# A change to a kernel

A Trainium2 kernel in raw Bass. Each change is traced through the code before it is run; then its result is given, and at the end why.

## The inputs

From the reference program:

~~~python
kernel_name = 'mk_adaln_ffn_d1_seqx_r4_c95fc1'
~~~

The reference program's inputs, by name, type and shape:

~~~text
x: float32 [32, 64, 1024]
itok_B_8_3872: int32 [32]
L0_cond_log_dt: float32 [64]
L0_cond_C: float32 [64, 64, 2]
L0_cond_log_A_real: float32 [64, 64]
L0_cond_A_imag: float32 [64, 64]
L0_cond_D: float32 [64]
L0_ffn_gate_qweight: int32 [128, 2752]
L0_ffn_gate_scales: float16 [8, 2752]
L0_ffn_gate_zeros: int32 [8, 344]
L0_ffn_up_qweight: int32 [128, 2752]
L0_ffn_up_scales: float16 [8, 2752]
L0_ffn_up_zeros: int32 [8, 344]
L0_ffn_down_qweight: int32 [344, 1024]
L0_ffn_down_scales: float16 [22, 1024]
L0_ffn_down_zeros: int32 [22, 128]
~~~

## The kernel

This version passes the check below. Parts that the changes do not touch are left out, as marked.

~~~python
from contextlib import ExitStack
import numpy as np
import concourse.bass as bass
from concourse import mybir
F32 = mybir.dt.float32
F32R = mybir.dt.float32r
F16 = mybir.dt.float16
BF16 = mybir.dt.bfloat16
I32 = mybir.dt.int32
U16 = mybir.dt.uint16
ALU = mybir.AluOpType
ACT = mybir.ActivationFunctionType
P = 128
B, H, L = 32, 64, 1024
NS = 64
HID, INTER, PACK, GROUP = 1024, 2752, 8, 128
KT = L // P
HG = 4
NG = H // HG
HC = 16
CHUNKS = ((0, 8), (8, 8), (16, 16), (32, 16), (48, 16))
NCH = len(CHUNKS)
AHEAD = 2
TOK = B * H
HALF = TOK // 2
HALF_G = NG // 2
KPAD = L + P
TRING = 8
G = 8
NT = 22
TAIL = NT - 1
M_TAIL = INTER - TAIL * P
TILES = 2 * NT
NH = HID // P
ROWS = G * NT
LAG = 11
QRING = 4
TURN_AT, TURN_STEP = 181, 8
TINY = float(2.0 ** -60)
MAGIC = float(1.5 * 2 ** 23)
TWO_PI = 2 * np.pi
# ... lines 42 to 47 left out
PI_BELOW = float(np.nextafter(np.float32(np.pi), np.float32(0)))
C_B, C_A, C_LCOL = 0, 32, 64
C_OFFR, C_OFFR_T, C_OFFL, C_OFFL_T, C_NHPI = 72, 73, 74, 75, 76
C_N = 80
# ... lines 52 to 63 left out
def shift_table():
    p = np.arange(P)
    return (4 * np.stack([(P - 1 - p) % PACK, p % PACK], 1)).astype(np.int32)
class Count:
    def __init__(self, sem):
        self.sem, self.n = sem, 0
    def inc(self, ins):
        ins.then_inc(self.sem, 1)
        self.n += 1
    def value(self):
        return self.n
def is_tail(tau):
    return tau % NT == TAIL
def full_before(tau):
    return tau - tau // NT
def turns_before(n):
    return sum(TURN_AT + TURN_STEP * j < n for j in range(4))
def down_at(tau, hid):
    n = NH * tau + hid
    return n + turns_before(n)
def turn_at(hf, j):
    if hf == 0:
        return TURN_AT + TURN_STEP * j + 1 + j
    return NH * TILES + 4 + j
def load_at(m, tau):
    if m in ("g", "u"):
        return "gu".index(m) if tau == 0 else 2 * tau + full_before(tau) - 1 + "gu".index(m)
    ahead = 0 if tau + 1 == TILES else 1 if is_tail(tau + 1) else 2
    return 2 * tau + full_before(tau + 1) + 1 + ahead
def build_program(nc, x, itok, log_dt, C, log_A, A_imag, D, gq, gs, gz, uq, us, uz, dq, ds, dz,
                  ctab, stab, ident_in, out):
    kpad = nc.dram_tensor("kernel_padded", (H, KPAD), F32, kind="Internal").ap()
    rows_back = nc.dram_tensor("rows_backwards", (2, HID // PACK, INTER), I32, kind="Internal").ap()
    zscr = nc.dram_tensor("zeros_plus_one", (3, ROWS, P), BF16, kind="Internal").ap()
    with ExitStack() as ctx:
        def sb(name, shape, dt=F32):
            return ctx.enter_context(nc.sbuf_tensor(name, shape, dt))
        def sem(name):
            return ctx.enter_context(nc.semaphore(name))
        pair = [ctx.enter_context(nc.psum_tensor(f"pair{i}", [P, 2, 512], F32)) for i in range(4)]
        bank = [pair[i // 2][:, i % 2, :] for i in range(8)]
        xs = sb("xs", [P, 2, KT, HALF], F32R)
        ratio = sb("ratio", [P, 2, ROWS])
        s_down = sb("s_down", [P, ROWS])
        shifts = sb("shifts", [P, 2], I32)
        ident16 = sb("ident16", [P, P], F16)
        with ExitStack() as over:
            def sbo(name, shape, dt=F32):
                return over.enter_context(nc.sbuf_tensor(name, shape, dt))
            u_all = sbo("u_all", [P, NG, KT, P])
            toep = sbo("toep", [P, TRING, L])
            (e_r, e_l, th_r, th_l, turns, s_r, p_1, p_2) = (
                sbo(n, [P, HC, 32]) for n in ("e_r", "e_l", "th_r", "th_l", "turns", "s_r", "p_1", "p_2"))
            right, left = th_r, th_l
            k_sb = sbo("k_sb", [32, HC, 32])
            par = sbo("par", [P, 4, H])
            zero = sbo("zero", [H, P])
            ident = sbo("ident", [P, P])
            with ExitStack() as early:
                def sbe(name, shape, dt=F32):
                    return early.enter_context(nc.sbuf_tensor(name, shape, dt))
                logs = sbe("logs", [H, 1 + NS])
                exps = sbe("exps", [H, 1 + NS])
                power = sbe("power", [H, 1 + NS])
                power_i = sbe("power_i", [H, 1 + NS], I32)
                rest = sbe("rest", [H, 1 + NS])
                c_in = sbe("c_in", [H, NS, 2])
                ai_in = sbe("ai_in", [H, NS])
                dt, eA = exps[:, 0:1], exps[:, 1:1 + NS]
                (are, are_arg, aim, exp_are, half_aim, arg_s, arg_c, sn, cs, em1, t1, t2, t3, zr, zi, inv) = (
                    sbe(n, [H, NS]) for n in ("are", "are_arg", "aim", "exp_are", "half_aim", "arg_s", "arg_c", "sn",
                                              "cs", "em1", "t1", "t2", "t3", "zr", "zi", "inv"))
            y_nat = sbo("y_nat", [P, 2, KT, P])
            tab = sbo("tab", [P, C_N])
            lens_i = sbo("lens_i", [P, B], I32)
# ... lines 139 to 141 left out
            with ExitStack() as once:
                par_h = once.enter_context(nc.sbuf_tensor("par_h", [H, 4, 2, NS], F32))
# ... lines 144 to 150 left out
        with ExitStack() as half_2:
            y2 = half_2.enter_context(nc.sbuf_tensor("y2", [P, KT, HALF], F32))
        o16 = sb("o16", [P, NH, HALF], F16)
        x_fin = sb("x_fin", [P, 4, HID])
        acc = sb("acc", [P, NH, HALF])
        sil = sb("sil", [P, 2, 512])
        mid_h = sb("mid_h", [P, 2, HALF], F32R)
# ... lines 158 to 176 left out
        d_clear, rows_back_in = sem("d_clear"), sem("rows_back_in")
        u_turned, conv_mm, y_ready = sem("u_turned"), sem("conv_mm"), sem("y_ready")
        x1_cast, x1_split = sem("x1_cast"), sem("x1_split")
        rows_clear, rows_in, s_ready, s_turned = sem("rows_clear"), sem("rows_in"), sem("s_ready"), sem("s_turned")
        z_ready, z_stored, shifts_in, ident16_ready = (
            sem("z_ready"), sem("z_stored"), sem("shifts_in"), sem("ident16_ready"))
        turn_ps = bank[0:2]
        conv_ps = [bank[2:4], bank[4:6]]
        k_ps, par_ps = bank[6], bank[7]
        s_ps = bank[0:2]
        q_loaded = [sem(f"q_loaded{i}") for i in range(QRING)]
        q_shifted, centered = sem("q_shifted"), sem("centered")
        gate_mm, gate_scaled, up_mm, up_scaled = sem("gate_mm"), sem("gate_scaled"), sem("up_mm"), sem("up_scaled")
        mid_done, midh_done, midl_done = sem("mid_done"), sem("midh_done"), sem("midl_done")
        down_mm, down_taken = sem("down_mm"), sem("down_taken")
        x2_cast, x2_split = sem("x2_cast"), sem("x2_split")
        o16_done = [sem("o16_done0"), sem("o16_done1")]
        x_fin_in = [sem(f"x_fin_in{i}") for i in range(8)]
        out_ready, out_stored = sem("out_ready"), [sem(f"out_stored{i}") for i in range(4)]
        gate_ps, down_ps, up_ps = pair[0], [pair[1], pair[2]], pair[3]
        def x_rows(g):
            return bass.AP(x.tensor, g * (HG * L), [[H * L, B], [L, HG], [1, L]])
        def x_in(g):
            return u_all[:, g].rearrange("p c r -> p (c r)")
        def x_slot(hf, tt):
            if hf == 1 and tt >= 4:
                return q_in[tt - 4][:].rearrange("p g n -> p (g n)").bitcast(F32)
            return x_fin[:, tt % 4, :]
        block = ctx.enter_context(nc.Block())
        @block.sync
        def _(sp):
# ... lines 208 to 211 left out
            sp.dma_start(x_in(0), x_rows(0)).then_inc(x_loaded[0], 16)
            sp.dma_start(ident[:], ident_in).then_inc(ident_in_sb, 16)
            sp.dma_start(x_in(1), x_rows(1)).then_inc(x_loaded[1], 16)
            sp.dma_start(c_in[:], C).then_inc(c_loaded, 16)
# ... lines 216 to 222 left out
            def store_kernels(c):
                h0, n = CHUNKS[c]
                sp.wait_ge(k_sb_ready, c + 1)
                dst = bass.AP(kpad.tensor, h0 * KPAD, [[32, 32], [KPAD, n], [1, 32]])
                sp.dma_start(dst, k_sb[:, 0:n, :]).then_inc(k_stored, 16)
                sp.wait_ge(k_stored, 16 * (c + 1))
            def load_toeplitz(g):
                for hh in range(HG):
                    slot = HG * (g % 2) + hh
                    if g >= 2:
                        sp.wait_ge(conv_mm, (g - 2) * HG + hh + 1)
                    src = bass.AP(kpad.tensor, (g * HG + hh) * KPAD, [[1, P], [1, L]])
                    sp.dma_start(toep[:, slot, :], src).then_inc(t_loaded[slot], 16)
            def load_rows():
                sp.wait_ge(rows_clear, 2)
                for m, s in ((0, gs), (1, us)):
# ... lines 239 to 242 left out
                    sp.dma_start(s_rows[5 * G:6 * G, 0, 1, M_TAIL * m:M_TAIL * m + M_TAIL],
                                 bass.AP(s.tensor, TAIL * P, [[INTER, G], [1, M_TAIL]])).then_inc(rows_in, 16)
                sp.dma_start(s_rows[:, 2, 0, :], bass.AP(ds.tensor, 0, [[P, P], [1, P]])).then_inc(rows_in, 16)
                sp.dma_start(s_rows[0:ROWS - P, 2, 1, :],
                             bass.AP(ds.tensor, P * P, [[P, ROWS - P], [1, P]])).then_inc(rows_in, 16)
                zw, row = P // PACK, INTER // PACK
                for m, z in ((0, gz), (1, uz)):
# ... lines 250 to 253 left out
                    sp.dma_start(z_rows[5 * G:6 * G, 0, 1, zw // 2 * m:zw // 2 * m + zw // 2],
                                 bass.AP(z.tensor, TAIL * zw, [[row, G], [1, zw // 2]])).then_inc(rows_in, 16)
                sp.dma_start(z_rows[:, 2, 0, :], bass.AP(dz.tensor, 0, [[zw, P], [1, zw]])).then_inc(rows_in, 16)
                sp.dma_start(z_rows[0:ROWS - P, 2, 1, :],
# ... lines 258 to 265 left out
            def turn_rows(r):
                for e, q in ((0, gq), (1, uq)):
                    sp.dma_start(bass.AP(rows_back.tensor, (e * (HID // PACK) + 15 - r) * INTER,
                                         [[16 * INTER, G], [INTER // 2, 2], [1, INTER // 2]]),
                                 bass.AP(q.tensor, r * INTER, [[16 * INTER, G], [INTER // 2, 2], [1, INTER // 2]])
                                 ).then_inc(rows_back_in, 16)
            def load_weights(m, tau):
                nonlocal loads
                hf, t = divmod(tau, NT)
                slot = loads % QRING
                if loads >= QRING:
                    sp.wait_ge(centered, loads - QRING + 1)
                loads += 1
                rows = 16 * INTER
                if m == "d" and t == TAIL:
                    for part in range(2):
                        sp.dma_start(q_in[slot][M_TAIL * part:M_TAIL * part + M_TAIL].rearrange("p g n -> p (g n)"),
                                     bass.AP(dq.tensor, 16 * t * HID, [[HID, M_TAIL // PACK], [0, PACK], [1, HID]])
                                     ).then_inc(q_loaded[slot], 16)
                elif m == "d":
                    sp.dma_start(q_in[slot][:].rearrange("p g n -> p (g n)"),
                                 bass.AP(dq.tensor, 16 * t * HID, [[HID, P // PACK], [0, PACK], [1, HID]])
                                 ).then_inc(q_loaded[slot], 16)
                elif t == TAIL:
                    for e in range(2):
                        for g in range(G):
                            sp.dma_start(q_in[slot][:, g, M_TAIL * e:M_TAIL * e + M_TAIL],
                                         bass.AP(rows_back.tensor, e * (HID // PACK) * INTER + P * t + rows * g,
                                                 [[INTER, 16], [0, PACK], [1, M_TAIL]])
                                         ).then_inc(q_loaded[slot], 16)
                else:
                    e = "gu".index(m)
                    for g in range(G):
                        sp.dma_start(q_in[slot][:, g, :],
                                     bass.AP(rows_back.tensor, e * (HID // PACK) * INTER + P * t + rows * g,
                                             [[INTER, 16], [0, PACK], [1, P]])
                                     ).then_inc(q_loaded[slot], 16)
                sp.dma_start(z_in[slot][:].rearrange("p g n -> p (g n)"),
                             bass.AP(zscr.tensor, ("gud".index(m) * ROWS + G * t) * P, [[0, P], [1, G * P]])
                             ).then_inc(q_loaded[slot], 16)
            for g in range(NG - 2):
                if g % 4 == 2 and AHEAD + g // 4 < NCH:
                    store_kernels(AHEAD + g // 4)
                if g == NG - 4:
                    sp.wait_ge(k_mm, NCH)
                    sp.wait_ge(z_stored, 32)
                    sp.wait_ge(rows_back_in, 16 * 32)
                    load_weights("g", 0)
                    load_weights("u", 0)
                load_toeplitz(g + 2)
                if g < 8:
                    for r in (2 * g, 2 * g + 1):
                        turn_rows(r)
                if g == 5:
                    sp.wait_ge(z_ready, 1)
                    for part, n in ((0, P), (1, ROWS - P)):
                        sp.dma_start(zscr[:, P * part:P * part + n, :].rearrange("m r n -> r m n"),
                                     z_one[0:n, :, part, :]).then_inc(z_stored, 16)
            def load_x(hf, tt):
                sp.dma_start(x_slot(hf, tt), x_rows(hf * HALF_G + tt)).then_inc(x_fin_in[tt if hf else tt % 4], 16)
            def store_out(hf, tt):
                dst = bass.AP(out.tensor, (hf * HALF_G + tt) * (HG * L), [[H * L, B], [L, HG], [1, L]])
                sp.dma_start(dst, x_slot(hf, tt)).then_inc(out_stored[tt % 4], 16)
            sp.wait_ge(y_ready, 2 * NG)
            sp.wait_ge(x1_split, HALF_G)
            for tau in range(TILES):
                if tau + 1 < TILES:
                    load_weights("g", tau + 1)
                    if not is_tail(tau + 1):
                        load_weights("u", tau + 1)
                load_weights("d", tau)
                if tau == NT + 1:
                    sp.wait_ge(x2_split, KT)
                    for tt in range(4):
                        load_x(0, tt)
                if NT + 3 <= tau < NT + 7:
                    for tt in range(2 * (tau - NT - 3), 2 * (tau - NT - 3) + 2):
                        if tt % 2 == 0:
                            sp.wait_ge(out_ready, tt // 2 + 1)
                        else:
                            sp.wait_ge(down_taken, turn_at(0, tt // 2) + 1)
                        store_out(0, tt)
                        if 2 <= tt < 6:
                            sp.wait_ge(out_stored[tt - 2], 16)
                            load_x(0, tt + 2)
            for tt in range(4):
                sp.wait_ge(out_stored[tt], 16 * 2)
            for tt in range(4):
                load_x(1, tt)
            sp.wait_ge(centered, loads)
            for tt in range(4, HALF_G):
                load_x(1, tt)
            for tt in range(HALF_G):
                if tt % 2 == 0:
                    sp.wait_ge(out_ready, 4 + tt // 2 + 1)
                else:
                    sp.wait_ge(down_taken, turn_at(1, tt // 2) + 1)
                store_out(1, tt)
            for tt in range(4):
                sp.wait_ge(out_stored[tt], 16 * 4)
        @block.gpsimd
        def _(pool):
            pool.memset(d_row[:], 0.0).then_inc(d_clear, 1)
            pool.memset(zero[:], 0.0).then_inc(const_ready, 1)
            pool.memset(s_rows[:], 1.0).then_inc(rows_clear, 1)
            pool.memset(z_rows[:], 0).then_inc(rows_clear, 1)
            pool.wait_ge(const_ready, 1)
            pool.dma_start(kpad[:, L:KPAD], zero[:]).then_inc(zero_stored, 16)
            for g in range(HALF_G):
                pool.wait_ge(x1_cast, g + 1)
                here = slice(P * g, P * g + P)
                pool.tensor_tensor(xs[:, 1, :, here], y_nat[:, g % 2], xs[:, 0, :, here].bitcast(F32), ALU.subtract
                                   ).then_inc(x1_split, 1)
            def split_mid(tau):
                n = M_TAIL if is_tail(tau) else P
                pool.wait_ge(mid_done, tau + 1)
                if tau >= 2:
                    pool.wait_ge(down_mm, down_at(tau - 2, NH - 1) + 1)
                whole = sil[0:n].rearrange("p a b -> p (a b)")
                pool.tensor_copy(mid_h[0:n, tau % 2], whole).then_inc(midh_done, 1)
                pool.wait_ge(midh_done, tau + 1)
                low = mid_h[M_TAIL:P, tau % 2] if is_tail(tau) else mid_l[:, tau % 2]
                pool.tensor_tensor(low, whole, mid_h[0:n, tau % 2].bitcast(F32), ALU.subtract).then_inc(midl_done, 1)
                if is_tail(tau):
                    pool.wait_ge(midl_done, tau + 1)
            def split_x2(kt):
                pool.wait_ge(x2_cast, kt + 1)
                pool.tensor_tensor(xs[:, 1, kt, :], y2[:, kt, :], xs[:, 0, kt, :].bitcast(F32), ALU.subtract
                                   ).then_inc(x2_split, 1)
            def cast_out(hid):
                pool.wait_ge(x2_split, KT)
                pool.wait_ge(down_taken, down_at(TAIL, hid) + 1)
                pool.tensor_copy(o16[:, hid, :], acc[:, hid, :]).then_inc(o16_done[0], 1)
            for tau in range(TILES):
                if tau == TAIL:
                    for kt in range(4):
                        split_x2(kt)
                split_mid(tau)
                if tau == TAIL:
                    for kt in range(4, KT):
                        split_x2(kt)
                    for hid in range(3):
                        cast_out(hid)
                if tau == NT:
                    for hid in range(3, NH):
                        cast_out(hid)
        @block.scalar
        def _(act):
            act.wait_ge(ident_in_sb, 16)
            act.copy(ident16[:], ident[:]).then_inc(ident16_ready, 1)
            def functions_first(i):
                act.wait_ge(f_args, i + 1)
                if i == 0:
                    act.activation(exp_are[:], are_arg[:], ACT.Exp).then_inc(f_done, 1)
                elif i == 1:
                    act.activation(sn[:], arg_s[:], ACT.Sin).then_inc(f_done, 1)
                else:
                    act.activation(cs[:], arg_c[:], ACT.Sin).then_inc(f_done, 1)
            def functions_right(c):
                n = CHUNKS[c][1]
                act.wait_ge(f_args, c * 5 + 4)
                act.activation(e_r[:, 0:n], e_r[:, 0:n], ACT.Exp).then_inc(f_done, 1)
                act.wait_ge(f_args, c * 5 + 5)
                act.activation(e_l[:, 0:n], e_l[:, 0:n], ACT.Exp).then_inc(f_done, 1)
                act.wait_ge(f_args, c * 5 + 6)
                act.activation(s_r[:, 0:n], s_r[:, 0:n], ACT.Sin).then_inc(f_done, 1)
            def functions_left(c):
                n = CHUNKS[c][1]
                act.wait_ge(f_args, c * 5 + 7)
                act.activation(p_1[:, 0:n], p_1[:, 0:n], ACT.Sin).then_inc(f_done, 1)
                act.wait_ge(f_args, c * 5 + 8)
                act.activation(p_2[:, 0:n], p_2[:, 0:n], ACT.Sin, bias=tab[:, C_NHPI:C_NHPI + 1]).then_inc(f_done, 1)
            def take_turned(g):
                for k in range(2):
                    act.wait_ge(u_turned, 2 * g + k + 1)
                    act.copy(u_all[:, g, 4 * k:4 * k + 4, :].rearrange("p c (h b) -> p c h b", h=HG),
                             turn_ps[k].rearrange("p (c b h) -> p c h b", c=4, h=HG)).then_inc(u_all_ready, 1)
# ... lines 443 to 455 left out
            for g in range(NG):
                for c in (AHEAD + g // 4,):
# ... lines 458 to 461 left out
                    if g < HALF_G:
                        act.wait_ge(y_ready, 2 * g + 2)
                        act.copy(xs[:, 0, :, P * g:P * g + P], y_nat[:, g % 2]).then_inc(x1_cast, 1)
            def scale_gate(tau, g):
                hf, t = divmod(tau, NT)
                for tb in range(2):
                    act.wait_ge(gate_mm, 2 * (G * tau + g) + tb + 1)
                    act.activation(gate_ps[:, tb, :], gate_ps[:, tb, :], ACT.Copy,
                                   scale=ratio[:, 0, G * t + g:G * t + g + 1]).then_inc(gate_scaled, 1)
            def take_gate(tau):
                hf, t = divmod(tau, NT)
                if tau:
                    act.wait_ge(midl_done, tau)
                n, to = (M_TAIL, P - M_TAIL) if t == TAIL else (P, 0)
                for tb in range(2):
                    act.wait_ge(gate_mm, 2 * (G * tau + G - 1) + tb + 1)
                    act.activation(sil[to:to + n, tb, :], gate_ps[0:n, tb, :], ACT.Silu,
                                   scale=ratio[0:n, 0, G * t + G - 1:G * t + G]).then_inc(gate_scaled, 1)
            def scale_up(tau, g):
                hf, t = divmod(tau, NT)
                for tb in range(2):
                    act.wait_ge(up_mm, 2 * (G * full_before(tau) + g) + tb + 1)
                    act.activation(up_ps[:, tb, :], up_ps[:, tb, :], ACT.Copy,
                                   scale=ratio[:, 1, G * t + g:G * t + g + 1]).then_inc(up_scaled, 1)
            for tau in range(TILES):
                for g in range(G):
                    if g < G - 1:
                        scale_gate(tau, g)
                    else:
                        take_gate(tau)
                    if tau == TAIL:
                        act.copy(xs[:, 0, g, :], y2[:, g, :]).then_inc(x2_cast, 1)
                    if g < G - 1 and not is_tail(tau):
                        scale_up(tau, g)
            for hid in range(NH):
                act.wait_ge(down_taken, down_at(TILES - 1, hid) + 1)
                act.copy(o16[:, hid, :], acc[:, hid, :]).then_inc(o16_done[1], 1)
        @block.vector
        def _(dve):
            step = Count(dve_step)
            def do(*steps):
                for ins in steps:
                    step.inc(ins)
                dve.wait_ge(dve_step, step.value())
            def col(i):
                return tab[:, i:i + 1]
            dve.wait_ge(logs_in, 32)
            def times(out_, a_, b_):
                return dve.tensor_tensor(out_, a_, b_, ALU.mult)
            def fma(out_, a_, c, b_):
                return dve.scalar_tensor_tensor(out=out_, in0=a_, scalar=c, in1=b_, op0=ALU.mult, op1=ALU.add)
            def series(p, r):
                yield dve.tensor_scalar(p, r, 1 / 5040.0, None, ALU.mult)
                for c in (1 / 720.0, 1 / 120.0, 1 / 24.0, 1 / 6.0, 0.5, 1.0):
                    yield dve.scalar_tensor_tensor(out=p, in0=p, scalar=c, in1=r, op0=ALU.add, op1=ALU.mult)
# ... lines 517 to 576 left out
            def wide(v, c):
                h0, n = CHUNKS[c]
                return bass.AP(par[:].tensor, h0 + v * H, [[4 * H, P], [1, n], [0, 32]])
            def exponents(c0, c):
                return bass.AP(tab[:].tensor, c0, [[C_N, P], [0, CHUNKS[c][1]], [1, 32]])
            def arguments(c):
                n = CHUNKS[c][1]
                if c:
                    dve.wait_ge(lr_ready, c)
                    dve.wait_ge(k_mm, c)
                dve.tensor_tensor(e_r[:, 0:n], wide(0, c), exponents(C_B, c), ALU.mult).then_inc(f_args, 1)
                dve.tensor_tensor(e_l[:, 0:n], wide(0, c), exponents(C_A, c), ALU.mult).then_inc(f_args, 1)
                dve.tensor_tensor(th_r[:, 0:n], wide(1, c), exponents(C_B, c), ALU.mult)
                do(dve.tensor_tensor(th_l[:, 0:n], wide(1, c), exponents(C_A, c), ALU.mult))
            def reduce(arg, th, tu, off, off_t):
                do(dve.tensor_scalar(tu, th, 1 / TWO_PI, col(off_t), ALU.mult, ALU.add))
                do(dve.tensor_scalar(tu, tu, MAGIC, MAGIC, ALU.add, ALU.subtract))
                do(fma(arg, tu, -PI1, th))
                do(fma(arg, tu, -PI2, arg))
                do(fma(arg, tu, -PI3, arg))
                do(dve.tensor_scalar(arg, arg, col(off), PI_BELOW, ALU.add, ALU.min))
            def reduce_right(c):
                n = CHUNKS[c][1]
                reduce(s_r[:, 0:n], th_r[:, 0:n], turns[:, 0:n], C_OFFR, C_OFFR_T)
                dve.tensor_scalar(s_r[:, 0:n], s_r[:, 0:n], -PI_BELOW, None, ALU.max).then_inc(f_args, 1)
            def reduce_left(c):
                n = CHUNKS[c][1]
                a, b = p_1[:, 0:n], p_2[:, 0:n]
                reduce(a, th_l[:, 0:n], turns[:, 0:n], C_OFFL, C_OFFL_T)
                do(dve.tensor_scalar(a, a, -PI_BELOW, None, ALU.max))
                do(dve.scalar_tensor_tensor(out=b, in0=a, scalar=-1.0, in1=a, op0=ALU.mult, op1=ALU.max))
                dve.sem_inc(f_args, 2)
            def combine(c):
                n = CHUNKS[c][1]
                a, b = p_1[:, 0:n], p_2[:, 0:n]
                dve.wait_ge(f_done, c * 5 + 8)
                dve.tensor_tensor(right[:, 0:n], e_r[:, 0:n], s_r[:, 0:n], ALU.mult)
                do(dve.tensor_tensor(a, a, wide(2, c), ALU.mult))
                do(dve.tensor_tensor(b, b, wide(3, c), ALU.mult))
                do(dve.tensor_tensor(a, a, b, ALU.subtract))
                dve.tensor_tensor(left[:, 0:n], a, e_l[:, 0:n], ALU.mult).then_inc(lr_ready, 1)
            def take_kernel(c):
                h0, n = CHUNKS[c]
                dve.wait_ge(k_mm, c + 1)
                if c > 0:
                    dve.wait_ge(k_stored, c * 16)
                do(dve.tensor_copy(k_sb[:, 0:n], k_ps[0:32, 0:32 * n].rearrange("p (h b) -> p h b", h=n)))
                d_piece = bass.AP(d_row[:].tensor, h0, [[H, 32], [1, n], [1, 1]])
                dve.tensor_tensor(k_sb[:, 0:n, 31:32], k_sb[:, 0:n, 31:32], d_piece, ALU.add).then_inc(k_sb_ready, 1)
            def take_conv(g):
                if 2 <= g < HALF_G:
                    dve.wait_ge(x1_split, g - 1)
                for k in range(2):
                    here = 0 if g < HALF_G else P * (g - HALF_G)
# ... lines 631 to 637 left out
            def unpack_rows():
# ... lines 639 to 648 left out
                dve.tensor_copy(s_full[:, 2], s_rows[:, 2]).then_inc(s_ready, 1)
                dve.tensor_tensor(s_full[:, 0:2], s_rows[:, 0:2], s_none[:], ALU.add).then_inc(s_ready, 1)
            def take_scales():
                dve.wait_ge(s_turned, 1)
# ... lines 653 to 661 left out
            def shift_weights(m):
                nonlocal loads
                slot = loads % QRING
                dve.wait_ge(q_loaded[slot], q_due[slot])
                loads += 1
                dve.tensor_scalar(q_in[slot][:], q_in[slot][:], shifts[:, m == "d":1 + (m == "d")], 15,
                                  ALU.logical_shift_right, ALU.bitwise_and).then_inc(q_shifted, 1)
            q_due = [0] * QRING
            def shift(m, tau):
                parts = (1 if m == "d" else G) * (1 + is_tail(tau)) + 1
                q_due[loads % QRING] += 16 * parts
                shift_weights(m)
            def center(m, tau):
                slot = (loads - 1) % QRING
                if tau >= 2 and m == "g":
                    dve.wait_ge(gate_mm, 2 * G * (tau - 1))
                if tau >= 2 and m == "u":
                    dve.wait_ge(up_mm, 2 * G * full_before(tau - 1))
                if tau >= 2 and m == "d":
                    dve.wait_ge(down_mm, down_at(tau - 2, NH - 1) + 1)
                dve.wait_ge(q_shifted, loads)
                to, q, z = w[m][tau % 2][:], q_in[slot][:], z_in[slot][:]
                if m == "d":
                    q, z = q.rearrange("p g n -> p (g n)"), z.rearrange("p g n -> p (g n)")
                dve.tensor_tensor(to, q, z, ALU.subtract).then_inc(centered, 1)
            def multiply(tau):
                hf, t = divmod(tau, NT)
                dve.wait_ge(gate_scaled, 2 * G * (tau + 1))
                if t == TAIL:
                    n0 = P - M_TAIL
                    dve.scalar_tensor_tensor(out=sil[0:M_TAIL], in0=gate_ps[n0:P],
                                             scalar=ratio[n0:P, 0, G * t + G - 1:G * t + G], in1=sil[n0:P],
                                             op0=ALU.mult, op1=ALU.mult).then_inc(mid_done, 1)
                else:
                    dve.wait_ge(up_mm, 2 * G * (full_before(tau) + 1))
                    dve.scalar_tensor_tensor(out=sil[:], in0=up_ps[:], scalar=ratio[:, 1, G * t + G - 1:G * t + G],
                                             in1=sil[:], op0=ALU.mult, op1=ALU.mult).then_inc(mid_done, 1)
            def take_down(tau, hid):
                hf, t = divmod(tau, NT)
                at = down_at(tau, hid)
                ps = down_ps[at % 2][:].rearrange("p a b -> p (a b)")
                scale = s_down[:, NH * t + hid:NH * t + hid + 1]
                dve.wait_ge(down_mm, at + 1)
                if t == 0:
                    if hf == 1:
                        dve.wait_ge(o16_done[0], hid + 1)
                    dve.tensor_scalar(acc[:, hid, :], ps, scale, None, ALU.mult).then_inc(down_taken, 1)
                else:
                    dve.wait_ge(down_taken, down_at(tau - 1, hid) + 1)
                    dve.scalar_tensor_tensor(out=acc[:, hid, :], in0=ps, scalar=scale, in1=acc[:, hid, :],
                                             op0=ALU.mult, op1=ALU.add).then_inc(down_taken, 1)
            def finish(hf, j):
                at = turn_at(hf, j)
                dve.wait_ge(down_mm, at + 1)
                for i in range(2):
                    tt = 2 * j + i
                    dve.wait_ge(x_fin_in[tt if hf else tt % 4], 48 if hf and tt < 4 else 16 if hf else 16 * (tt // 4 + 1))
                    to = x_slot(hf, tt)
                    dve.tensor_tensor(to, down_ps[at % 2][:, i, :].bitcast(F16), to, ALU.add
                                      ).then_inc(out_ready if i == 0 else down_taken, 1)
            dve.wait_ge(tab_in, 16)
            arguments(0)
            reduce_right(0)
            reduce_left(0)
            combine(0)
            dve.wait_ge(lens_in, 16)
            do(dve.tensor_copy(lens[:], lens_i[:]))
# ... lines 729 to 756 left out
                    center("gu"[g - 13], 0)
            for tau in range(TILES):
                for g in range(G):
                    if g == 0 and tau:
                        multiply(tau - 1)
                    n = G * tau + g - LAG
                    if n >= 0:
                        take_down(n // NH, n % NH)
                    if TURN_AT <= n < TURN_AT + 4 * TURN_STEP and (n - TURN_AT) % TURN_STEP == 0:
                        finish(0, (n - TURN_AT) // TURN_STEP)
                    if tau + 1 < TILES:
                        if g == 1:
                            shift("g", tau + 1)
                        if g == 2:
                            center("g", tau + 1)
                        if not is_tail(tau + 1):
                            if g == 3:
                                shift("u", tau + 1)
                            if g == 4:
                                center("u", tau + 1)
                    if g == 5:
                        shift("d", tau)
                    if g == 6:
                        center("d", tau)
            multiply(TILES - 1)
            for n in range(G * TILES - LAG, G * TILES):
                take_down(n // NH, n % NH)
            for j in range(4):
                finish(1, j)
        @block.tensor
        def _(pe):
            pe.wait_ge(ident_in_sb, 16)
            def turn(g):
                for k in range(2):
                    if k == 0:
                        pe.wait_ge(x_loaded[g], 16)
                    if g:
                        pe.wait_ge(u_all_ready, 2 * g + k - 1)
                    for c in range(4 * k, 4 * k + 4):
                        mm = pe.transpose(turn_ps[k][:, P * (c % 4):P * (c % 4) + P], x_in(g)[:, P * c:P * c + P],
                                          ident[:])
                    mm.then_inc(u_turned, 1)
            for g in range(8):
                turn(g)
            pe.wait_ge(par_ready, 8)
            for v in range(4):
                mm = pe.transpose(par_ps[:, v * H:(v + 1) * H], par_h[:, v, :, :].rearrange("p n s -> p (n s)"),
                                  ident[0:H, 0:H])
            mm.then_inc(par_turned, 1)
            for g in range(8, 13):
                turn(g)
            def multiply_kernel(c):
                pe.wait_ge(lr_ready, c + 1)
                if c:
                    pe.wait_ge(k_sb_ready, c)
                for h in range(CHUNKS[c][1]):
                    mm = pe.matmul(k_ps[0:32, 32 * h:32 * h + 32], left[:, h, :], right[:, h, :],
                                   start=True, stop=True)
                mm.then_inc(k_mm, 1)
            def convolve(hc, q):
                g, half_ = hc * 4 + q, q % 2
                for hh in range(HG):
# ... lines 819 to 830 left out
                    for d in range(KT):
                        mm = pe.matmul(
# ... lines 833 to 835 left out
                            start=(d == 0), stop=(d == KT - 1))
                    mm.then_inc(conv_mm, 1)
            def turn_scales():
                pe.wait_ge(s_ready, 2)
                for m in range(3):
                    to = s_ps[m // 2][:, 256 * (m % 2):256 * (m % 2) + ROWS]
                    pe.transpose(to[:, 0:P], s_full[:, m, 0, :], ident[:])
                    mm = pe.transpose(to[:, P:ROWS], s_full[0:ROWS - P, m, 1, :], ident[0:ROWS - P, 0:ROWS - P])
                mm.then_inc(s_turned, 1)
            multiply_kernel(0)
            for g in range(13, NG):
# ... lines 847 to 852 left out
            def gate(tau, g):
                hf, t = divmod(tau, NT)
                if g == 0:
                    pe.wait_ge(centered, load_at("g", tau) + 1)
                    if tau == 0:
                        pe.wait_ge(x1_split, HALF_G)
                    if tau and is_tail(tau - 1):
                        pe.wait_ge(mid_done, tau)
                if tau == NT:
                    pe.wait_ge(x2_split, g + 1)
                for tb in range(2):
                    if G * tau + g:
                        pe.wait_ge(gate_scaled, 2 * (G * tau + g) - 1 + tb)
                    for part in range(2):
                        mm = pe.matmul(gate_ps[:, tb, :], w["g"][tau % 2][:, g, :],
                                       xs[:, part, g, 512 * tb:512 * tb + 512],
                                       start=g == 0 and part == 0, stop=part == 1, skip_group_check=g > 0)
                    mm.then_inc(gate_mm, 1)
            def up(tau, g):
                if g == 0:
                    pe.wait_ge(centered, load_at("u", tau) + 1)
                    if tau:
                        pe.wait_ge(mid_done, tau)
                for tb in range(2):
                    if g:
                        pe.wait_ge(up_scaled, 2 * ((G - 1) * full_before(tau) + g) - 1 + tb)
                    for part in range(2):
                        mm = pe.matmul(up_ps[:, tb, :], w["u"][tau % 2][:, g, :],
                                       xs[:, part, g, 512 * tb:512 * tb + 512],
                                       start=g == 0 and part == 0, stop=part == 1, skip_group_check=g > 0)
                    mm.then_inc(up_mm, 1)
            def down(tau, hid):
                at = down_at(tau, hid)
                if hid == 0:
                    pe.wait_ge(centered, load_at("d", tau) + 1)
                    pe.wait_ge(midl_done, tau + 1)
                if at == 0:
                    pe.wait_ge(y_ready, 2 * NG)
                if at >= 2:
                    pe.wait_ge(down_taken, at - 1)
                parts = (mid_h,) if is_tail(tau) else (mid_h, mid_l)
                for tb in range(2):
                    for part, mid in enumerate(parts):
                        mm = pe.matmul(down_ps[at % 2][:, tb, :], w["d"][tau % 2][:, P * hid:P * hid + P],
                                       mid[:, tau % 2, 512 * tb:512 * tb + 512],
                                       start=part == 0, stop=part == len(parts) - 1)
                mm.then_inc(down_mm, 1)
            def turn_out(hf, j):
                at = turn_at(hf, j)
                if j == 0:
                    pe.wait_ge(o16_done[hf], NH)
                    pe.wait_ge(ident16_ready, 1)
                pe.wait_ge(down_taken, at - 1)
                for i in range(2):
                    to = down_ps[at % 2][:, i, :].bitcast(F16)
                    for hid in range(NH):
                        mm = pe.transpose(to[:, P * hid:P * hid + P],
                                          o16[:, hid, P * (2 * j + i):P * (2 * j + i) + P], ident16[:])
                mm.then_inc(down_mm, 1)
            pe.wait_ge(k_sb_ready, NCH)
            for tau in range(TILES):
                for g in range(G):
                    gate(tau, g)
                    n = G * tau + g - LAG
                    if n >= 0:
                        down(n // NH, n % NH)
                    if TURN_AT <= n < TURN_AT + 4 * TURN_STEP and (n - TURN_AT) % TURN_STEP == 0:
                        turn_out(0, (n - TURN_AT) // TURN_STEP)
                    if not is_tail(tau):
                        up(tau, g)
            for n in range(G * TILES - LAG, G * TILES):
                down(n // NH, n % NH)
            for j in range(4):
                turn_out(1, j)
_INS = ["x", "itok_B_8_3872", "L0_cond_log_dt", "L0_cond_C", "L0_cond_log_A_real", "L0_cond_A_imag", "L0_cond_D",
        "L0_ffn_gate_qweight", "L0_ffn_gate_scales", "L0_ffn_gate_zeros",
        "L0_ffn_up_qweight", "L0_ffn_up_scales", "L0_ffn_up_zeros",
        "L0_ffn_down_qweight", "L0_ffn_down_scales", "L0_ffn_down_zeros"]
def kernel(**inputs):
    import concourse.bacc as _bacc
    from concourse.bass_utils import run_bass_kernel_spmd as _run
    nc = _bacc.Bacc("TRN2", target_bir_lowering=False, num_devices=1)
    arrays, args = {}, []
    def give(name, a):
        arrays[name] = a
        args.append(nc.dram_tensor(name, a.shape, mybir.dt.from_np(a.dtype), kind="ExternalInput").ap())
# ... lines 939 to 943 left out
    args.append(nc.dram_tensor("out_0_dram", (B, H, L), F32, kind="ExternalOutput").ap())
# ... lines 945 to 948 left out
~~~

## The check

Each version is built for the chip and then run in the instruction-level simulator with its race detector on. The run must end, and the outputs must be finite and agree with the reference within bounds. A version can fail by a data race, a semaphore race, a deadlock, NaN or inf, wrong values, a read of memory that it has not written, or a refusal by the build. The simulator fills memory that was never written with NaN and refuses most reads of bytes that still belong to an earlier tile.

## Change 1, to the kernel above

~~~diff
--- before.py
+++ after.py
@@ -81,10 +81,9 @@
 def down_at(tau, hid):
     n = NH * tau + hid
     return n + turns_before(n)
-def turn_at(hf, j):
-    if hf == 0:
-        return TURN_AT + TURN_STEP * j + 1 + j
-    return NH * TILES + 4 + j
+def turn_at(j):
+    return TURN_AT + TURN_STEP * j + 1 + j
+LAST = TILES - 1
 def load_at(m, tau):
     if m in ("g", "u"):
         return "gu".index(m) if tau == 0 else 2 * tau + full_before(tau) - 1 + "gu".index(m)
@@ -107,6 +106,7 @@
         s_down = sb("s_down", [P, ROWS])
         shifts = sb("shifts", [P, 2], I32)
         ident16 = sb("ident16", [P, P], F16)
+        ident = sb("ident", [P, P])
         with ExitStack() as over:
             def sbo(name, shape, dt=F32):
                 return over.enter_context(nc.sbuf_tensor(name, shape, dt))
@@ -118,7 +118,6 @@
             k_sb = sbo("k_sb", [32, HC, 32])
             par = sbo("par", [P, 4, H])
             zero = sbo("zero", [H, P])
-            ident = sbo("ident", [P, P])
             with ExitStack() as early:
                 def sbe(name, shape, dt=F32):
                     return early.enter_context(nc.sbuf_tensor(name, shape, dt))
@@ -190,10 +189,18 @@
         mid_done, midh_done, midl_done = sem("mid_done"), sem("midh_done"), sem("midl_done")
         down_mm, down_taken = sem("down_mm"), sem("down_taken")
         x2_cast, x2_split = sem("x2_cast"), sem("x2_split")
-        o16_done = [sem("o16_done0"), sem("o16_done1")]
+        o16_done = sem("o16_done")
         x_fin_in = [sem(f"x_fin_in{i}") for i in range(8)]
+        last_mid, last_high, last_low = sem("last_mid"), sem("last_high"), sem("last_low")
+        last_mm, last_taken = sem("last_mm"), sem("last_taken")
+        sum_mm, sum_copied = sem("sum_mm"), sem("sum_copied")
+        last_turned, last_added = sem("last_turned"), sem("last_added")
         out_ready, out_stored = sem("out_ready"), [sem(f"out_stored{i}") for i in range(4)]
         gate_ps, down_ps, up_ps = pair[0], [pair[1], pair[2]], pair[3]
+        def last_ps(e):
+            return (pair[3], pair[0])[e // 2 % 2][:, e % 2, :]
+        def last_turn_ps(tt):
+            return (pair[3], pair[0])[(tt - 4) // 2][:, tt % 2, :].bitcast(F16)
         def x_rows(g):
             return bass.AP(x.tensor, g * (HG * L), [[H * L, B], [L, HG], [1, L]])
         def x_in(g):
@@ -308,6 +315,7 @@
                     store_kernels(AHEAD + g // 4)
                 if g == NG - 4:
                     sp.wait_ge(k_mm, NCH)
+                    sp.wait_ge(x1_split, HALF_G)
                     sp.wait_ge(z_stored, 32)
                     sp.wait_ge(rows_back_in, 16 * 32)
                     load_weights("g", 0)
@@ -343,7 +351,7 @@
                         if tt % 2 == 0:
                             sp.wait_ge(out_ready, tt // 2 + 1)
                         else:
-                            sp.wait_ge(down_taken, turn_at(0, tt // 2) + 1)
+                            sp.wait_ge(down_taken, turn_at(tt // 2) + 1)
                         store_out(0, tt)
                         if 2 <= tt < 6:
                             sp.wait_ge(out_stored[tt - 2], 16)
@@ -356,10 +364,10 @@
             for tt in range(4, HALF_G):
                 load_x(1, tt)
             for tt in range(HALF_G):
-                if tt % 2 == 0:
-                    sp.wait_ge(out_ready, 4 + tt // 2 + 1)
+                if tt < 4:
+                    sp.wait_ge(sum_copied, 2 * (tt + 1))
                 else:
-                    sp.wait_ge(down_taken, turn_at(1, tt // 2) + 1)
+                    sp.wait_ge(last_added, tt - 3)
                 store_out(1, tt)
             for tt in range(4):
                 sp.wait_ge(out_stored[tt], 16 * 4)
@@ -395,8 +403,8 @@
             def cast_out(hid):
                 pool.wait_ge(x2_split, KT)
                 pool.wait_ge(down_taken, down_at(TAIL, hid) + 1)
-                pool.tensor_copy(o16[:, hid, :], acc[:, hid, :]).then_inc(o16_done[0], 1)
-            for tau in range(TILES):
+                pool.tensor_copy(o16[:, hid, :], acc[:, hid, :]).then_inc(o16_done, 1)
+            for tau in range(LAST):
                 if tau == TAIL:
                     for kt in range(4):
                         split_x2(kt)
@@ -493,9 +501,14 @@
                         act.copy(xs[:, 0, g, :], y2[:, g, :]).then_inc(x2_cast, 1)
                     if g < G - 1 and not is_tail(tau):
                         scale_up(tau, g)
-            for hid in range(NH):
-                act.wait_ge(down_taken, down_at(TILES - 1, hid) + 1)
-                act.copy(o16[:, hid, :], acc[:, hid, :]).then_inc(o16_done[1], 1)
+            act.wait_ge(down_mm, down_at(LAST - 2, NH - 1) + 1)
+            for tb in range(2):
+                act.wait_ge(last_mid, tb + 1)
+                act.copy(mid_h[0:M_TAIL, LAST % 2, 512 * tb:512 * tb + 512], sil[0:M_TAIL, tb]).then_inc(last_high, 1)
+            for tt in range(4):
+                act.wait_ge(sum_mm, tt + 1)
+                for i in range(2):
+                    act.copy(x_slot(1, tt)[:, 512 * i:512 * i + 512], down_ps[tt % 2][:, i, :]).then_inc(sum_copied, 1)
         @block.vector
         def _(dve):
             step = Count(dve_step)
@@ -704,19 +717,43 @@
                 dve.wait_ge(down_mm, at + 1)
                 if t == 0:
                     if hf == 1:
-                        dve.wait_ge(o16_done[0], hid + 1)
+                        dve.wait_ge(o16_done, hid + 1)
                     dve.tensor_scalar(acc[:, hid, :], ps, scale, None, ALU.mult).then_inc(down_taken, 1)
                 else:
                     dve.wait_ge(down_taken, down_at(tau - 1, hid) + 1)
                     dve.scalar_tensor_tensor(out=acc[:, hid, :], in0=ps, scalar=scale, in1=acc[:, hid, :],
                                              op0=ALU.mult, op1=ALU.add).then_inc(down_taken, 1)
-            def finish(hf, j):
-                at = turn_at(hf, j)
+            def multiply_last(tb):
+                n0, r0 = P - M_TAIL, G * TAIL + G - 1
+                dve.wait_ge(gate_scaled, 2 * G * TILES - 1 + tb)
+                dve.scalar_tensor_tensor(out=sil[0:M_TAIL, tb], in0=gate_ps[n0:P, tb], scalar=ratio[n0:P, 0, r0:r0 + 1],
+                                         in1=sil[n0:P, tb], op0=ALU.mult, op1=ALU.mult).then_inc(last_mid, 1)
+            def split_last(tb):
+                here = slice(512 * tb, 512 * tb + 512)
+                dve.wait_ge(last_high, tb + 1)
+                dve.tensor_tensor(mid_h[M_TAIL:P, LAST % 2, here], sil[0:M_TAIL, tb],
+                                  mid_h[0:M_TAIL, LAST % 2, here].bitcast(F32), ALU.subtract).then_inc(last_low, 1)
+                dve.wait_ge(last_low, tb + 1)
+            def take_last(e):
+                tb, hid = divmod(e, NH)
+                here = slice(512 * tb, 512 * tb + 512)
+                dve.wait_ge(last_mm, e + 1)
+                dve.wait_ge(down_taken, down_at(LAST - 1, hid) + 1)
+                dve.scalar_tensor_tensor(out=o16[:, hid, here], in0=last_ps(e),
+                                         scalar=s_down[:, NH * TAIL + hid:NH * TAIL + hid + 1], in1=acc[:, hid, here],
+                                         op0=ALU.mult, op1=ALU.add).then_inc(last_taken, 1)
+            def finish_last(tt):
+                dve.wait_ge(last_turned, tt - 3)
+                dve.wait_ge(x_fin_in[tt], 16)
+                to = x_slot(1, tt)
+                dve.tensor_tensor(to, last_turn_ps(tt), to, ALU.add).then_inc(last_added, 1)
+            def finish(j):
+                at = turn_at(j)
                 dve.wait_ge(down_mm, at + 1)
                 for i in range(2):
                     tt = 2 * j + i
-                    dve.wait_ge(x_fin_in[tt if hf else tt % 4], 48 if hf and tt < 4 else 16 if hf else 16 * (tt // 4 + 1))
-                    to = x_slot(hf, tt)
+                    dve.wait_ge(x_fin_in[tt % 4], 16 * (tt // 4 + 1))
+                    to = x_slot(0, tt)
                     dve.tensor_tensor(to, down_ps[at % 2][:, i, :].bitcast(F16), to, ALU.add
                                       ).then_inc(out_ready if i == 0 else down_taken, 1)
             dve.wait_ge(tab_in, 16)
@@ -763,7 +800,7 @@
                     if n >= 0:
                         take_down(n // NH, n % NH)
                     if TURN_AT <= n < TURN_AT + 4 * TURN_STEP and (n - TURN_AT) % TURN_STEP == 0:
-                        finish(0, (n - TURN_AT) // TURN_STEP)
+                        finish((n - TURN_AT) // TURN_STEP)
                     if tau + 1 < TILES:
                         if g == 1:
                             shift("g", tau + 1)
@@ -774,15 +811,22 @@
                                 shift("u", tau + 1)
                             if g == 4:
                                 center("u", tau + 1)
-                    if g == 5:
+                    if g == (1 if tau == LAST else 5):
                         shift("d", tau)
-                    if g == 6:
+                    if g == (2 if tau == LAST else 6):
                         center("d", tau)
-            multiply(TILES - 1)
-            for n in range(G * TILES - LAG, G * TILES):
-                take_down(n // NH, n % NH)
-            for j in range(4):
-                finish(1, j)
+            multiply_last(0)
+            multiply_last(1)
+            take_down(LAST - 1, NH - 3)
+            dve.wait_ge(down_mm, down_at(LAST - 2, NH - 1) + 1)
+            split_last(0)
+            split_last(1)
+            take_down(LAST - 1, NH - 2)
+            take_down(LAST - 1, NH - 1)
+            for e in range(2 * NH):
+                take_last(e)
+            for tt in range(4, HALF_G):
+                finish_last(tt)
         @block.tensor
         def _(pe):
             pe.wait_ge(ident_in_sb, 16)
@@ -897,10 +941,43 @@
                                        mid[:, tau % 2, 512 * tb:512 * tb + 512],
                                        start=part == 0, stop=part == len(parts) - 1)
                 mm.then_inc(down_mm, 1)
-            def turn_out(hf, j):
-                at = turn_at(hf, j)
+            def down_last(e):
+                tb, hid = divmod(e, NH)
+                if hid == 0:
+                    pe.wait_ge(last_low, tb + 1)
+                if e == 0:
+                    pe.wait_ge(centered, load_at("d", LAST) + 1)
+                if e == 2:
+                    pe.wait_ge(last_mid, 2)
+                if e >= 4:
+                    pe.wait_ge(last_taken, e - 3)
+                pe.matmul(last_ps(e), w["d"][LAST % 2][:, P * hid:P * hid + P],
+                          mid_h[:, LAST % 2, 512 * tb:512 * tb + 512], start=True, stop=True).then_inc(last_mm, 1)
+            def rows_first(tt):
+                if tt < 2:
+                    pe.wait_ge(down_taken, down_at(LAST - 1, NH - 2 + tt) + 1)
+                else:
+                    pe.wait_ge(sum_copied, 2 * (tt - 1))
+                pe.wait_ge(x_fin_in[tt], 48)
+                for i in range(2):
+                    pe.matmul(down_ps[tt % 2][:, i, :], ident[:], x_slot(1, tt)[:, 512 * i:512 * i + 512],
+                              start=True, stop=True)
+            def rows_second(tt):
+                pe.wait_ge(last_taken, NH)
+                for hid in range(NH):
+                    mm = pe.matmul(down_ps[tt % 2][:, hid // 4, P * (hid % 4):P * (hid % 4) + P],
+                                   o16[:, hid, P * tt:P * tt + P], ident16[:], start=False, stop=True,
+                                   skip_group_check=True)
+                mm.then_inc(sum_mm, 1)
+            def turn_last(tt):
+                pe.wait_ge(last_taken, 2 * NH)
+                for hid in range(NH):
+                    mm = pe.transpose(last_turn_ps(tt)[:, P * hid:P * hid + P], o16[:, hid, P * tt:P * tt + P], ident16[:])
+                mm.then_inc(last_turned, 1)
+            def turn_out(j):
+                at = turn_at(j)
                 if j == 0:
-                    pe.wait_ge(o16_done[hf], NH)
+                    pe.wait_ge(o16_done, NH)
                     pe.wait_ge(ident16_ready, 1)
                 pe.wait_ge(down_taken, at - 1)
                 for i in range(2):
@@ -917,13 +994,33 @@
                     if n >= 0:
                         down(n // NH, n % NH)
                     if TURN_AT <= n < TURN_AT + 4 * TURN_STEP and (n - TURN_AT) % TURN_STEP == 0:
-                        turn_out(0, (n - TURN_AT) // TURN_STEP)
+                        turn_out((n - TURN_AT) // TURN_STEP)
                     if not is_tail(tau):
                         up(tau, g)
-            for n in range(G * TILES - LAG, G * TILES):
-                down(n // NH, n % NH)
-            for j in range(4):
-                turn_out(1, j)
+            for hid in range(NH - 3, NH):
+                down(LAST - 1, hid)
+            for e in range(4):
+                down_last(e)
+            rows_first(0)
+            for e in range(4, 6):
+                down_last(e)
+            rows_first(1)
+            for e in range(6, 10):
+                down_last(e)
+            rows_second(0)
+            for e in range(10, 12):
+                down_last(e)
+            rows_second(1)
+            for e in range(12, 14):
+                down_last(e)
+            rows_first(2)
+            for e in range(14, 16):
+                down_last(e)
+            rows_second(2)
+            rows_first(3)
+            rows_second(3)
+            for tt in range(4, HALF_G):
+                turn_last(tt)
 _INS = ["x", "itok_B_8_3872", "L0_cond_log_dt", "L0_cond_C", "L0_cond_log_A_real", "L0_cond_A_imag", "L0_cond_D",
         "L0_ffn_gate_qweight", "L0_ffn_gate_scales", "L0_ffn_gate_zeros",
         "L0_ffn_up_qweight", "L0_ffn_up_scales", "L0_ffn_up_zeros",
~~~

### Trace

1. Hunks in order.
 - `turn_at(j)` loses its half; `LAST = 43`.
 - `ident` (512 B) moves from `over` to the permanent buffers.
 - Semaphores: `o16_done` becomes single; `last_*`, `sum_*` added. `last_ps` and `last_turn_ps` map onto pair3 and pair0.
 - sp: extra `wait_ge(x1_split, HALF_G)` at g=12; final stores wait on `sum_copied` or `last_added`.
 - pool: `split_mid` stops before tile 43.
 - act: writes the high part of `mid_h[0:64, 1]`, then copies `down_ps` to `x_slot(1, 0..3)`.
 - dve: `multiply_last`, `split_last`, `take_last`, `finish_last`; the d shift and center of tile 43 move to g=1 and 2.
 - pe: `down_last`, `rows_first`, `rows_second`, `turn_last` replace the tail.

2. Does moving `ident` break the overlays? Permanent bytes: 65536+1408+704+8+256+512 = 68424. `u_all` through `zero` start 512 B later, as do the later-phase buffers, so their relative overlap is unchanged. `y_nat`, `tab` and the following buffers keep their addresses, so later buffers creep 512 B up against them. An early-loaded `q_in` slot may now touch `y_nat`. The last readers of `y_nat` are act's cast and pool's `x1_split`; the new wait for 8 covers both, since the cast precedes `x1_cast`. The exact order of `w`, `q_in`, `z_in`, `s_full` lies in left-out lines, so this part is not settled further. `ident` itself is now overwritten by nobody, and its DMA is awaited by pe at the start.

3. Can the new sp wait deadlock? At g=12 sp has issued Toeplitz loads through kernel group 13. `x1_split` = 8 needs convolutions 0..7, which need loads issued by g=5, and kernel chunks stored at g=2, 6 and 10. Nothing it needs comes after g=12.

4. Moved d center. At tau=43, g=2, dve takes n=344+2-11=335 = (41,7) first, and `center` then waits for the same `down_mm` value, 340. PE issues that down at its own g=2. `w["d"][1]` is therefore free. Load order is unchanged, because the pass at tau=43 loads only d; `parts` = 1*2+1 = 3 increments of 16, matching two weight DMAs plus the z DMA.

5. Loop ends. The last in-loop n is 340 = (42,4) on pe and dve. Remaining are 341..343, which pe issues through `down(LAST - 1, hid)` for hid 5..7. Dve takes 5, then 6 and 7. Pool does 43 splits, and `take_gate(43)` waits for `midl_done` 43, so the counts agree.

6. `multiply_last(tb)`: gate_scaled totals 704; waits are 703 and 704, exactly the two increments of `take_gate(43)`. Does dve collide with act in PSUM? Dve reads bank tb=0 while act may read tb=1: different banks. It writes `sil[0:64, tb]`; act writes `sil[64:128]`. Pool's read of tile 42 is closed through act's wait on `midl_done`. One tensor operand lies in PSUM, which the Trainium skill's PSUM page permits.

7. `mid_h[:, 1]`: last read by down(41,7). Act waits `down_mm` 340, and so does dve before `split_last`. Act waits `last_mid`, dve waits `last_high`, then pe waits `last_low`. That chain also orders dve's own read of `sil` after its write. Both SBUF inputs of `split_last` start at partition 0, so no differing-quadrant hang arises.

8. `down_last(e)` banks: e=0,1 pair3; e=2,3 pair0; e=4,5 pair3 again. e=0 overwrites `up_ps`, read last by multiply(42); down(42,·) waited `midl_done` 43, which follows `mid_done` 43. e=2 waits `last_mid` 2, after both gate reads. e=4 waits `last_taken` 1, e=15 waits 12, so each bank's previous user (e-4) has been read. Centering of d is awaited at e=0. One matmul over 128 partitions sums the high and low halves, as the old single-part down did.

9. `take_last(e)`: is `acc` final? The wait for hid 7 is down_at(42,7)+1 = 343+4+1 = 348; `down_taken` totals 344 takes + 4 turns = 348. `o16` was read by `turn_out(3)` long before on pe; `last_mm` orders dve after it because matmuls complete in order. The scale index 168+hid is below 176.

10. `rows_first`: down(42,6) has at=346 in `down_ps[0]`, down(42,7) has 347 in `down_ps[1]`. Waits 347 and 348 fit tt=0 and 1. tt=2 waits `sum_copied` 2, tt=3 waits 4: the copies of tt-2. `x_fin_in[tt]` reaches 48 from loads tt, tt+4 of half 0, then half 1; sp issues the third after `out_stored` 32, with no wait on this pe work. The fp32 identity times 512 fp32 columns fills one bank exactly and gives x.

11. Does `rows_second` lose the x part? It uses start=False on columns whose bits `rows_first` set in the same two banks. Per the Trainium skill's PSUM page it adds there. Between the two, `down_last` touches only pairs 3 and 0, so no first-matmul flag clears these bits. o16 slice transposed by `ident16` gives [token, hidden]; hid 5 lands in bank 1 columns 128..255, output column 640, correct. `last_taken` 8 covers tokens 0..511, as tt 0..3 needs; later takes write other columns. `ident16_ready` was awaited in `turn_out(0)`.

12. Act copies after `sum_mm` tt+1 overwrite `x_slot(1, tt)`, read by pe earlier in order; sp stores at 2*(tt+1). Different `down_ps` pairs for neighbouring tt, and the `sum_copied` waits where a pair is used again, keep pe and act apart, closing the bank-collision question.

13. Ending: `turn_last` waits 16 takes, uses pair3 for tt 4,5 and pair0 for 6,7. `finish_last` waits `last_turned` 1..4 and `x_fin_in[tt]` 16; those loads into `q_in` follow `centered` = all loads. Stores wait `last_added` 1..4, and `out_stored` ends at 64 each.

14. Progress by hand: dve's take_down(42,5) needs only pe's first remaining down; `split_last` frees e=0; takes 0..7 need e up to 7, issued before `rows_second(0)`. x loads need dve's centers, already done at g=2. No cycle appears.

15. Weighing: the riskiest printed access is the accumulation of `rows_second` over `rows_first`, closed by `start=False` in undisturbed banks and `last_taken` NH. The residual doubt is the 512 B overlay shift in the left-out layout, partly met by the `x1_split` wait. The forecast is a pass.

Verdict before the run: it passes the check (chance of passing: 80 in 100).

### Result

The version passed the check. It also gave the right result on a Trainium2 chip.

## Why change 1 passed

A near version failed with a data race:

~~~text
RaceCondition: Single-core race (core 0)
WRITE(z_in1) without proper synchronization with prior op READ(y_nat) which is Pool instruction #17, but this WRITE is only synchronized with Pool instructions through #16. The current op is SDMA packets on HWDGE queue of SP (qSPDynamicHW) engines 0,1,2,3,4,5,6,7,8,9,10,11,12,13,14,15 (#153 on engine 0).
Prior Instruction I-1360 :  PL TensorTensor wait:S[x1_cast]>=7 out=[dt.float32r@xs_set+8960:[[16384, 128], [1024, 8], [1, 128]]] in=[dt.float32@y_nat_set:[[2048, 128], [1, 1024]], dt.float32@xs_set+768:[[16384, 128], [1024, 8], [1, 128]]] op=AluOpType.subtract  update:S[x1_split]++1
[cut]
~~~

From that version to this one:

~~~diff
--- before.py
+++ after.py
@@ -316,4 +316,5 @@
                 if g == NG - 4:
                     sp.wait_ge(k_mm, NCH)
+                    sp.wait_ge(x1_split, HALF_G)
                     sp.wait_ge(z_stored, 32)
                     sp.wait_ge(rows_back_in, 16 * 32)
~~~

The weakest place is the memory overlay. `ident`, 128 fp32 or 512 B per partition, moves from `over` to the permanent buffers. `y_nat` keeps its address, while the buffers that later reuse the space start 512 B higher. The loads of the first weight slots are issued at `g == NG - 4`, that is g=12, and write `q_in` and `z_in`.

The near version lacked only `sp.wait_ge(x1_split, HALF_G)`. Its message names the write to `z_in1`, the second load (`load_weights("u", 0)`), against Pool's read of `y_nat` in the subtract that waits `x1_cast` >= 7, which is g=6. SP was ordered only through the Pool instruction before it. That fits `dve.wait_ge(x1_split, g - 1)`, whose last value is 6, at g=7.

The added wait asks for 8, so all eight Pool reads are complete, and Act's casts too, because each subtract first waits for `x1_cast`. The deciding rule comes from code and message: a DMA that reuses bytes whose last reader is an engine's compute instruction must be ordered after that reader, here by a semaphore. In the starting kernel the likely protection was the 512 B lower placement, clear of `y_nat`; the layout lines are left out, so this is not confirmed. The chip run of this version was right; the near version on a chip is not run.

The trace in hindsight. Step 2 decided it: the later buffers "creep 512 B up" against `y_nat`, and the `x1_split` wait covers both last readers. It guessed at `q_in`; the message names `z_in1`, and the order of those buffers rested on left-out lines.

Step 3 is false in saying convolutions 0..7 need "kernel chunks stored at g=2, 6 and 10". Groups 0..7 use heads 0..31, and heads 16..31 are chunk 2, stored at g=2; g=6 and g=10 store chunks 3 and 4, heads 32..63. Its conclusion of no cycle stands.

Step 15 ranked the `rows_second` accumulation as riskiest, while the near version's break was the overlay. The result settles the doubt over the 512 B shift.

To carry over. When a buffer moves out of an overlaid scope, check which later buffers now reach bytes of an earlier phase, and whether the first early DMA into them waits for the last reader, here `x1_split` at its full count of 8 and not the 6 implied by another engine's wait.
